# A change to a kernel

A Trainium2 kernel in Tile for eight cores. Each change is traced through the code before it is run; then its result is given, and at the end why.

## The inputs

From the reference program:

~~~python
kernel_name = 'mk_decoder_postln_d1_seqx_r4_f95a65'
~~~

The reference program's inputs, by name, type and shape, before any split over the cores:

~~~text
x: bfloat16 [4, 512, 256]
ctx_768: bfloat16 [4, 512, 192]
L0_attn_W_qkv: bfloat16 [3072, 256]
L0_attn_W_out: bfloat16 [256, 1024]
L0_attn_b_out: bfloat16 [256]
L0_xattn_w_q: bfloat16 [256, 1024]
L0_xattn_w_k: bfloat16 [192, 1024]
L0_xattn_w_v: bfloat16 [192, 1024]
L0_xattn_w_o: bfloat16 [1024, 256]
L0_xattn_b_o: bfloat16 [256]
L0_ffn_gate_w: bfloat16 [8, 256]
L0_ffn_gate_up_proj: bfloat16 [8, 256, 512]
L0_ffn_down_proj: bfloat16 [8, 256, 256]
~~~

## The kernel

This version passes the check below. Parts that the changes do not touch are left out, as marked.

~~~python
from concourse import mybir
import concourse.bass as bass
from concourse.masks import make_identity
A = mybir.AluOpType
AF = mybir.ActivationFunctionType
AX = mybir.AxisListType
f32, f16, bf = mybir.dt.float32, mybir.dt.float16, mybir.dt.bfloat16
i32 = mybir.dt.int32
# ... lines 9 to 15 stand in the diff
        "x": (("core_a", "core_b"), None, None),
        "ctx_768": (("core_a", "core_b"), None, None),
    }
class Buf:
    def __init__(self, ap):
        self.ap, self.writer, self.readers = ap, None, []
    def __getitem__(self, k):
        return self.ap[k]
class Plan:
    def __init__(self):
        self.ops = []
    def op(self, eng, cost, fn, r=(), w=(), lag=0.0, bias=0.0, alts=()):
        deps = set()
        for b in r:
            if b.writer is not None:
                deps.add(b.writer)
        for b in w:
            if b.writer is not None:
                deps.add(b.writer)
            deps.update(b.readers)
        i = len(self.ops)
        deps.discard(i)
        self.ops.append([[(eng, cost, fn)] + list(alts), deps, lag, bias])
        for b in w:
            b.writer, b.readers = i, []
        for b in r:
            b.readers.append(i)
        return i
    def issue(self):
# ... lines 45 to 52 left out
        for i in range(n - 1, -1, -1):
            alts, _, lag, bias = self.ops[i]
# ... lines 55 to 66 left out
        while len(order) < n:
# ... lines 68 to 74 left out
            t, _, e, _, _, _ = min(cand, key=lambda q: q[0])
# ... lines 76 to 87 left out
def kernel(tc, ins, outs):
# ... lines 89 to 92 left out
    V_, S_, P_, T_ = nc.vector, nc.scalar, nc.gpsimd, nc.tensor
    with tc.sbuf_pool(name="w", bufs=1) as wp, tc.psum_pool(name="ps", bufs=1) as pp:
# ... lines 95 to 97 left out
        def W(shape, name, dt=bf):
            return wp.tile(shape, dt, name=name)
        def B(shape, name, dt=bf):
            return Buf(W(shape, name, dt))
        def parts(t, n):
            return [Buf(t[:, k]) for k in range(n)]
        class Ring:
            def __init__(self, n, shape, name, dt, pool=None):
                self.b = [Buf((pool or wp).tile(shape, dt, name=f"{name}_{k}")) for k in range(n)]
                self.k = 0
            def get(self):
                self.k += 1
                return self.b[(self.k - 1) % len(self.b)]
        xq = B([128, 2, 256], "xq"); WoT = B([128, 8, 256], "WoT"); wq = B([128, 2, 1024], "wq"); wo = B([128, 8, 256], "wo")
        gwn = B([8, 256], "gwn"); gT = B([128, 2, 8], "gT"); bo1 = B([128, 256], "bo1"); bo2 = B([128, 256], "bo2")
        ident = W([128, 128], "ident"); ident16 = W([128, 128], "ident16", f16)
        make_identity(nc, ident16[:])
        make_identity(nc, ident[:])
        mz = W([128, 1], "mz", f32); nc.gpsimd.memset(mz[:], -Z0)
        eps = W([128, 1], "eps", f32); nc.gpsimd.memset(eps[:], 1e-5)
        mh = W([128, 1], "mh", f32); nc.gpsimd.memset(mh[:], -0.5)
        onesf = W([128, 128], "onesf", f32); nc.gpsimd.memset(onesf[:], 1.0)
        bones = W([128, 2], "bones")
        nc.gpsimd.memset(bones[:], 0.0)
        nc.gpsimd.memset(bones[0:64, 0:1], 1.0)
        nc.gpsimd.memset(bones[64:128, 1:2], 1.0)
        iota8 = W([128, 8, 8], "iota8", f32)
        for k in range(8):
            nc.gpsimd.memset(iota8[:, :, k:k + 1], float(k))
        sel = W([8, 8, 128], "sel", f16)
        nc.gpsimd.tensor_copy(sel[:], ident16[0:8, 0:8].rearrange("p (a o) -> p a o", o=1).broadcast_to([8, 8, 128]))
        KT = W([128, 8, 512], "KT", f32); QT = W([128, 8, 256], "QT", f32)
        V = W([128, 4, 16, 65], "V", f16); KT2 = W([128, 8, 512], "KT2", f16); V2 = W([128, 4, 16, 65], "V2", f16)
        nc.gpsimd.memset(V[:, :, :, 64:65], 1.0)
        nc.gpsimd.memset(V2[:, :, :, 64:65], 1.0)
# ... lines 133 to 167 stand in the diff
        rPT = Ring(2, [128, 8, 128], "pTs", f16, ptpool)
        early = early_cm.__enter__()
        def E(shape, name, dt=bf):
# ... lines 171 to 188 stand in the diff
        dma(.8, wk[:, 0, :], ins["L0_xattn_w_k"][0:128, :], wk)
        dma(.4, wk[64:128, 1, :], ins["L0_xattn_w_k"][128:192, :], wk1)
        dma(.8, wv[:, 0, :], ins["L0_xattn_w_v"][0:128, :], wv)
        dma(.4, wv[64:128, 1, :], ins["L0_xattn_w_v"][128:192, :], wv1)
        dma(.4, xq[:], x[0, bass.ds(half * 256, 256), :].rearrange("(k p) d -> p k d", p=128), xq)
        dma(.2, bo1[:], ins["L0_attn_b_out"].rearrange("(o d) -> o d", o=1).broadcast_to([128, 256]), bo1)
        dma(.2, bo2[:], ins["L0_xattn_b_o"].rearrange("(o d) -> o d", o=1).broadcast_to([128, 256]), bo2)
        dma(.1, gwn[:], ins["L0_ffn_gate_w"][:, :], gwn)
        dma(1.6, wq[:], ins["L0_xattn_w_q"].rearrange("(k p) e -> p k e", p=128), wq)
        dma(1.6, wo[:], ins["L0_xattn_w_o"].rearrange("(k p) d -> p k d", p=128), wo)
        early_users = [xT, xqT, wk, wv, wk1, wv1] + cTb + list(WTb.values())
        def mms(out, pairs):
            def go():
                for k, (l, r) in enumerate(pairs):
                    T_.matmul(out, lhsT=l, rhs=r, start=k == 0, stop=k == len(pairs) - 1)
            return go
        def copy_any(dst, src, eng, r, w, n=512):
# ... lines 206 to 248 stand in the diff
            op("V", .08, lambda: V_.tensor_tensor(ry[:], rj[:].bitcast(f32), rj[:].bitcast(f32), A.mult), r=[rj], w=[ry])
            op("V", .08, lambda: V_.tensor_tensor(ry[:], ry[:], vs[:], A.mult), r=[vs], w=[ry])
            op("V", .08, lambda: V_.tensor_scalar(ry[:], ry[:], -0.5, 1.5, A.mult, A.add), w=[ry])
            op("V", .08, lambda: V_.tensor_tensor(isg[:, :, hs], ry[:], rj[:].bitcast(f32), A.mult), r=[ry, rj], w=[isgb[hg]])
            op("V", .08, lambda: V_.scalar_tensor_tensor(nbias[:, :, hs], vs[:], -Z0 / 16, isg[:, :, hs], A.mult, A.mult), r=[vs, isgb[hg]], w=[nbb[hg]])
        def project_v():
            for tk in range(4):
                for hh in range(2):
                    ps = rTS.get()
                    op("T", .45, mms(ps[:], [(xT[:, k, tk * 128:(tk + 1) * 128], WT[:, k, 2048 + hh * 512:2560 + hh * 512]) for k in range(2)]), r=[xT, WTb["v"]], w=[ps])
                    op("A", .48, lambda ps=ps, tk=tk, hh=hh: S_.activation(V[:, tk, hh * 8:(hh + 1) * 8, 0:64], ps[:].rearrange("p (a b) -> p a b", a=8), AF.Relu), r=[ps], w=[Vb[tk][hh]], alts=[("V", .6, lambda ps=ps, tk=tk, hh=hh: V_.tensor_scalar(V[:, tk, hh * 8:(hh + 1) * 8, 0:64], ps[:].rearrange("p (a b) -> p a b", a=8), 0.0, None, A.max))])
        def context_kv():
            for blk in range(8):
                ps = rTS.get()
                op("T", .45, mms(ps[:], [(wk[:, 0, blk * 128:(blk + 1) * 128], cT[:, 0, :]), (wk[64:128, 1, blk * 128:(blk + 1) * 128], cT[64:128, 1, :])]), r=[wk, wk1] + cTb, w=[ps])
                copy_any(KT2[:, blk, :], ps[:], "A", [ps], [KT2b[blk]])
            for tk in range(4):
                for hh in range(2):
                    ps = rTS.get()
                    op("T", .45, mms(ps[:], [(cT[:, 0, tk * 128:(tk + 1) * 128], wv[:, 0, hh * 512:(hh + 1) * 512]), (cT[64:128, 1, tk * 128:(tk + 1) * 128], wv[64:128, 1, hh * 512:(hh + 1) * 512])]), r=[wv, wv1] + cTb, w=[ps])
                    copy_any(V2[:, tk, hh * 8:(hh + 1) * 8, 0:64], ps[:].rearrange("p (a b) -> p a b", a=8), "A", [ps], [V2b[tk][hh]])
            pg = rTS.get()
            pgb = pg.ap[:].bitcast(bf)
            def gt():
                for k in range(2):
                    T_.transpose(pgb[:, k * 8:(k + 1) * 8], gwn[:, k * 128:(k + 1) * 128], ident[0:8, 0:8])
            op("T", .1, gt, r=[gwn], w=[pg])
            op("V", .08, lambda: V_.tensor_copy(gT[:], pgb[:, 0:16].rearrange("p (a b) -> p a b", a=2)), r=[pg], w=[gT])
        def load_late():
            def go():
                early_cm.__exit__(None, None, None)
                late_box["cm"] = tc.sbuf_pool(name="late", bufs=1, reuse_waits="tile")
                late = late_box["cm"].__enter__()
                late_box["gup"] = late.tile([128, 8, 2, 512], bf, name="gup"); late_box["dwn"] = late.tile([128, 8, 2, 256], bf, name="dwn")
                nc.sync.dma_start(out=late_box["gup"][:], in_=ins["L0_ffn_gate_up_proj"].rearrange("e (k p) q -> p e k q", p=128))
                nc.sync.dma_start(out=late_box["dwn"][:], in_=ins["L0_ffn_down_proj"].rearrange("e (k p) q -> p e k q", p=128))
            op("D", 9.5, go, r=early_users, w=early_users + [moe_w], lag=1.7)
# ... lines 286 to 293 stand in the diff
                        hp = slice(o_ * 64, o_ * 64 + 64)
                        T_.matmul(ss[o_][:], lhsT=QT[hp, blk, isl], rhs=KT[hp, blk, :], start=True, stop=True)
# ... lines 296 to 302 stand in the diff
                       alts=[("A", .71, lambda T=T, S=S, sc=sc: S_.activation(T[:], S[:], AF.Identity, bias=mz[:], scale=sc)),
                             ("V", .4, lambda T=T, S=S, sc=sc: V_.tensor_scalar(T[:], S[:], sc, -Z0, A.mult, A.add))])
        thr_of = {}
        def search(it, hg):
            t = dp = g = None
            get = lambda n: sm[hg][n].get()
# ... lines 309 to 319 stand in the diff
                            extra = []
                        else:
                            extra.append(ex)
                    d = get("d"); t = get("t")
                    vop(lambda cs=cs, d=d: V_.tensor_scalar(d[:], cs[:], 0.5, 256 - 46.5, A.mult, A.add), [cs] + extra, d)
# ... lines 325 to 337 stand in the diff
                for hh in range(ND):
                    M = (rMb if last else rM)[hg].get()
                    T = T16[hg][hh]
                    if p == 0:
                        op("V", .202, lambda M=M, T=T: V_.tensor_scalar(M[:], T[:], 0.0, None, A.is_ge), r=[T], w=[M])
                    elif not last:
                        op("V", .263, lambda M=M, T=T, t=t, hh=hh: V_.tensor_scalar(M[:], T[:], t[:, hh:hh + 1], None, A.is_ge), r=[T, t], w=[M])
                    else:
                        op("V", .263, lambda M=M, T=T, t=t, hh=hh: V_.tensor_scalar(M[:], T[:], t[:, hh:hh + 1], -BIG, A.is_ge, A.mult), r=[T, t], w=[M])
                    idn = ident if last else ident16
                    op("T", .29, mms(cnt[:, hh, :], [(idn[:], M[:, k * 64:(k + 1) * 64]) for k in range(8)]), r=[M], w=[countb[hg][hh]])
                    if last:
                        Y = rY[hg].get()
# ... lines 351 to 358 stand in the diff
                vop(lambda c=c, d=d: V_.tensor_scalar(d[:], c[:], 46.5, None, A.subtract), [c], d)
                if p == 0:
                    t = get("t")
                    vop(lambda c=c, t=t: V_.tensor_scalar(t[:], c[:], 46.5, GAIN, A.subtract, A.mult), [c], t)
                else:
                    aw = get("aw"); dm = get("dm"); u = get("u"); pr = get("pr"); fl = get("fl"); gn = get("gn"); tn = get("t")
                    vop(lambda pr=pr, d=d, dp=dp: V_.tensor_tensor(pr[:], d[:], dp[:], A.mult), [d, dp], pr)
                    vop(lambda aw=aw, d=d: V_.tensor_tensor(aw[:], d[:], d[:], A.mult), [d], aw)
                    if p == 1:
                        vop(lambda fl=fl, pr=pr: V_.tensor_scalar(fl[:], pr[:], 0.0, -0.4 * GAIN, A.is_lt, A.mult), [pr], fl)
                        vop(lambda gn=gn, fl=fl: V_.tensor_scalar(gn[:], fl[:], GAIN, None, A.add), [fl], gn)
                    else:
                        vop(lambda fl=fl, pr=pr: V_.tensor_scalar(fl[:], pr[:], 0.0, -0.4, A.is_lt, A.mult), [pr], fl)
                        vop(lambda gn=gn, fl=fl, g=g: V_.scalar_tensor_tensor(gn[:], fl[:], 1.0, g[:], A.add, A.mult), [fl, g], gn)
                    vop(lambda dm=dm, aw=aw, d=d: V_.scalar_tensor_tensor(dm[:], aw[:], 16.0, d[:], A.is_gt, A.mult), [aw, d], dm)
                    vop(lambda u=u, dm=dm, gn=gn: V_.tensor_tensor(u[:], dm[:], gn[:], A.mult), [dm, gn], u)
                    vop(lambda tn=tn, t=t, u=u: V_.tensor_tensor(tn[:], t[:], u[:], A.add), [t, u], tn)
                    t = tn; g = gn
# ... lines 377 to 391 stand in the diff
                    p = rP.get()
                if hh % 2:
                    op("V", .663, lambda p=p, S=S, e=e, hh=hh: V_.scalar_tensor_tensor(p[:, hh % 2, :], S[:], th[:, hh:hh + 1], e[:], A.is_ge, A.mult), r=[S, th, e], w=[p])
                else:
                    mk = rMK.get()
                    op("V", .396, lambda mk=mk, S=S, hh=hh: V_.tensor_scalar(mk[:], S[:], th[:, hh:hh + 1], None, A.is_ge), r=[S, th], w=[mk])
                    op("P", 1.11, lambda p=p, mk=mk, e=e, hh=hh: P_.tensor_tensor(p[:, hh % 2, :], mk[:], e[:], A.mult), r=[mk, e], w=[p])
                if hh % 2 == 0:
# ... lines 400 to 431 stand in the diff
                tb[name] = Ring(n, shape, "t_" + name, dt)
            return tb[name].get()
        def transpose_cols(src, srcb, n, eng="A"):
            pt = rTS.get()
            ptv = pt.ap[:].bitcast(f16)
            def go():
                for k in range(n):
                    T_.transpose(ptv[:, k * 128:(k + 1) * 128], src[:, k * 128:(k + 1) * 128], ident16[:])
            op("T", .065 * n, go, r=srcb, w=[pt])
            dst = tl([128, n, 128], f"tc{n}", f16, 1 if n == 8 else 3)
            dv, sv = dst[:], ptv[:, 0:n * 128].rearrange("p (a b) -> p a b", a=n)
            op("A", .05 + n * .1075, lambda: S_.copy(dv, sv), r=[pt], w=[dst], alts=[("V", .07 + n * .066, lambda: V_.tensor_copy(dv, sv))])
            return dst
        def layernorm(r, o, o16=None):
            st = tl([128, 6], "st"); mv = tl([128, 2], "mv"); rs = tl([128, 1], "rs")
            op("V", .33, lambda: V_.bn_stats(st[:], r[:]), r=[r], w=[st])
            op("V", .08, lambda: V_.bn_aggr(mv[:], st[:]), r=[st], w=[mv])
            op("P", .15, lambda: P_.tensor_tensor(rs[:], mv[:, 1:2], eps[:], A.add), r=[mv], w=[rs])
            op("P", .5, lambda: P_.tensor_tensor(rs[:], rs[:], mh[:], A.pow), w=[rs])
            for d in ([o16] if o16 else []) + [o]:
                op("V", .33, lambda d=d: V_.tensor_scalar(d[:], r[:], mv[:, 0:1], rs[:], A.subtract, A.mult), r=[r, mv, rs], w=[d])
        def proj(w_, w, resid, name):
            po = rTO.get()
            ot = OTt[w_]
            op("T", 8 * .115, mms(po[:, 0:256], [(ot[:, k, :], w[:, k, :]) for k in range(8)]), r=OTb[w_] + [w], w=[po])
            r = tl([128, 256], name)
            op("V", .34, lambda: V_.tensor_tensor(r[:], po[:, 0:256], resid[:], A.add), r=[po, resid], w=[r])
            return r
        def tail(it):
            xb = tl([128, 256], "xb")
            op("P", .63, lambda: P_.tensor_tensor(xb[:], xq[:, it, :], bo1[:], A.add), r=[xq, bo1], w=[xb])
            r1 = proj(0, WoT, xb, "r1")
            x1 = tl([128, 256], "x1")
            x1b = tl([128, 256], "x1b", f16)
            layernorm(r1, x1, x1b)
            xr = tl([128, 256], "xr")
            op("P", .63, lambda: P_.tensor_tensor(xr[:], x1[:], bo2[:], A.add), r=[x1, bo2], w=[xr])
            x1T = transpose_cols(x1b.ap, [x1b], 2)
            Q2 = tl([128, 8, 128], "Q2", f16); q2b = tl_parts.setdefault("Q2", [Buf(None), Buf(None)])
            for b4 in range(2):
                ps = rTS.get()
                def q2mm(ps=ps, b4=b4):
                    for b in range(4):
                        blk = b4 * 4 + b
# ... lines 476 to 482 stand in the diff
                def s2(s=s, h=h, hp=hp):
                    for j in range(4):
                        T_.matmul(s[:, j * 128:(j + 1) * 128], lhsT=KT2[hp, h // 2, j * 128:(j + 1) * 128], rhs=Q2[hp, h // 2, :], start=True, stop=True)
# ... lines 486 to 497 stand in the diff
            layernorm(r2, x2, x2b)
            x2l = tl([128, 256], "x2l", f16)
            op("V", .33, lambda: V_.tensor_tensor(x2l[:], x2[:], x2b[:], A.subtract), r=[x2, x2b], w=[x2l])
            x2T = transpose_cols(x2b.ap, [x2b], 2)
            x2lT = transpose_cols(x2l.ap, [x2l], 2)
            pr_ = rTO.get()
            op("T", .15, mms(pr_[:, 0:8], [(a_[:, k, :], gT[:, k, :]) for a_ in (x2T, x2lT) for k in range(2)]), r=[x2T, x2lT, gT], w=[pr_])
            t8 = tl([128, 8], "t8"); nm = tl([128, 1], "nm"); pe = tl([128, 8], "pe"); z = tl([128, 1], "z")
            rt = tl([128, 8], "rt"); den = tl([128, 1], "den"); rt16 = tl([128, 8], "rt16", f16)
            def vop(fn, r, w):
                op("V", .077, fn, r=r, w=[w])
            vop(lambda: V_.max(t8[:], pr_[:, 0:8]), [pr_], t8)
            vop(lambda: V_.tensor_scalar(nm[:], t8[:, 0:1], -1.0, None, A.mult), [t8], nm)
            op("A", .3, lambda: S_.activation(pe[:], pr_[:, 0:8], AF.Exp, bias=nm[:], accum_out=z[:]), r=[pr_, nm], w=[pe, z])
            vop(lambda: V_.scalar_tensor_tensor(rt[:], pr_[:, 0:8], t8[:, 1:2], pe[:], A.is_ge, A.mult), [pr_, t8, pe], rt)
            vop(lambda: V_.tensor_reduce(den[:], rt[:], AX.X, A.add), [rt], den)
            vop(lambda: V_.scalar_tensor_tensor(z[:], z[:], 1e-9, den[:], A.mult, A.add), [den], z)
            vop(lambda: V_.scalar_tensor_tensor(den[:], z[:], 1e-9, den[:], A.mult, A.add), [z], den)
            vop(lambda: V_.reciprocal(den[:], den[:]), [], den)
            vop(lambda: V_.tensor_scalar(rt16[:], rt[:], den[:], 0.5, A.mult, A.mult), [rt, den], rt16)
# ... lines 518 to 520 left out
            op("V", .15, lambda: V_.tensor_copy(rT[:], ptr.ap[:].bitcast(f16)[0:8, 0:128]), r=[ptr], w=[rT])
            R = tl([128, 8, 128], "R", f16); rb = tl_parts.setdefault("R", [Buf(None), Buf(None)])
# ... lines 523 to 530 left out
            for e_ in range(8):
                xs = tl([128, 2, 128], "xs", f16, 3)
                op("P", .63, lambda xs=xs, e_=e_: P_.tensor_tensor(xs[:], x2T[:], R[:, e_:e_ + 1, :].broadcast_to([128, 2, 128]), A.mult), r=[x2T, rb[e_ // 4]], w=[xs],
                   alts=[("V", .2, lambda xs=xs, e_=e_: V_.tensor_tensor(xs[:], x2T[:], R[:, e_:e_ + 1, :].broadcast_to([128, 2, 128]), A.mult))])
                ps = rTS.get()
                def gu(ps=ps, e_=e_, b0=0, rhs=x2T):
                    gup = late_box["gup"]
                    for b in range(b0, b0 + 2):
                        mms(ps[:, b * 128:(b + 1) * 128], [(gup[:, e_, k, b * 128:(b + 1) * 128], rhs[:, k, :]) for k in range(2)])()
                gb = Buf(None); ub = Buf(None)
                op("T", .26, gu, r=[x2T, moe_w], w=[ps, gb])
                op("T", .26, lambda gu=gu, xs=xs: gu(b0=2, rhs=xs), r=[xs, moe_w, gb], w=[ub])
                th = tl([128, 256], "th", f32, 2)
                op("A", .265, lambda th=th, ps=ps: S_.activation(th[:], ps[:, 0:256], AF.Tanh, scale=0.5), r=[ps, gb], w=[th])
                hg = tl([128, 256], "hg", f16, 2)
                op("V", .335, lambda hg=hg, th=th, ps=ps: V_.scalar_tensor_tensor(hg[:], th[:], 1.0, ps[:, 0:256], A.add, A.mult), r=[th, ps], w=[hg])
                hh = tl([128, 2, 128], "hh", f16, 2)
                op("V", .335, lambda hg=hg, hh=hh, ps=ps: V_.tensor_tensor(hh[:], hg[:].rearrange("p (a b) -> p a b", a=2), ps[:, 256:512].rearrange("p (a b) -> p a b", a=2), A.mult), r=[hg, ps, ub], w=[hh])
                def dn(hh=hh, e_=e_):
                    for k in range(2):
                        T_.matmul(pd[:, 0:256], lhsT=hh[:, k, :], rhs=late_box["dwn"][:, e_, k, :], start=e_ == 0 and k == 0, stop=e_ == 7 and k == 1)
                op("T", .24, dn, r=[hh, moe_w], w=[pd])
            acc = tl([128, 256], "acc")
            op("V", .34, lambda: V_.tensor_tensor(acc[:], pd[:, 0:256], x2[:], A.add), r=[pd, x2], w=[acc])
# ... lines 555 to 585 stand in the diff
            def ps_s(dt=f32, n=512):
                return bank()[:, 0:n]
            def ps_t(dt=bf, n=1024):
                return bank()[:].bitcast(dt)
            def ps_o(n=512):
                psn[0] += 1
                return banks[4 + psn[0] % 2][:, 0:n]
            def evict(dst, src):
                nc.scalar.copy(dst, src)
            class sb:
                wide_ = [b_.ap for g_ in S32 for b_ in g_]
                half_ = [b_.ap for g_ in T16 for b_ in g_]
# ... lines 598 to 609 left out
                def tile(cls, shape, dt, name, tag=None, bufs=1):
                    n = 1
                    for q_ in shape[1:]:
                        n *= q_
                    if name not in cls.held:
                        cls.held[name] = [0, [cls.place(n, dt) for _ in range(2 if name == "tc2" else 1)]]
                    h_ = cls.held[name]
                    h_[0] += 1
                    v_ = h_[1][h_[0] % len(h_[1])]
                    return v_ if len(shape) == 2 else v_.rearrange("p (a b) -> p a b", a=shape[1])
            def transpose_cols(src, n):
                pt = ps_t(f16)
# ... lines 622 to 635 left out
            def norm_heads(O, po, h0):
                rc = sb.tile([128, 4, 1], f32, name="rc")
                nc.vector.reciprocal(rc[:], po[:, :, 64:65])
                nc.vector.tensor_tensor(O[:, h0 * 64:(h0 + 4) * 64].rearrange("p (a b) -> p a b", a=4), po[:, :, 0:64], rc[:].broadcast_to([128, 4, 64]), A.mult)
            def proj(O, w, resid):
                OT = transpose_cols(O, 8)
                po = ps_o(256)
# ... lines 643 to 647 left out
            for it in range(2):
# ... lines 649 to 651 left out
                O = sb.tile([128, 1024], f16, name="O")
                for h in range(16):
# ... lines 654 to 657 left out
                    sg = sb.tile([128, 512], f32, name="sg")
                    nc.scalar.copy(sf[:], s[:])
                    m8 = sb.tile([128, 7, 8], f32, name="m8")
# ... lines 661 to 672 left out
                    pT = transpose_cols(p, 4)
                    if h % 4 == 0:
                        po = ps_o(260).rearrange("p (a b) -> p a b", a=4)
# ... lines 676 to 687 left out
                for b4 in range(2):
                    ps = ps_s()
                    for b in range(4):
                        blk = b4 * 4 + b
# ... lines 692 to 694 left out
                O2 = sb.tile([128, 1024], f16, name="O2")
                for h in range(16):
# ... lines 697 to 704 left out
                    pT = transpose_cols(e, 4)
                    if h % 4 == 0:
                        po = ps_o(260).rearrange("p (a b) -> p a b", a=4)
# ... lines 708 to 749 left out
                    hg = sb.tile([128, 256], f32, name="hg")
                    nc.vector.scalar_tensor_tensor(hg[:], th[:], 1.0, ps[:, 0:256], A.add, A.mult)
                    hh = sb.tile([128, 2, 128], f16, name="hh")
# ... lines 753 to 762 left out
        for c0, lo, hi in ((0, -0.5, 7.5), (32, 2.0 ** -15, 0.125), (64, 1e-30, 1e30)):
            op("V", .1, lambda c0=c0, lo=lo: V_.tensor_scalar(ok[:, c0:c0 + 32], chk[:, c0:c0 + 32], lo, None, A.is_ge), r=chk_users, w=[okb])
            op("V", .1, lambda c0=c0, hi=hi: V_.scalar_tensor_tensor(ok[:, c0:c0 + 32], chk[:, c0:c0 + 32], hi, ok[:, c0:c0 + 32], A.is_le, A.mult), r=chk_users, w=[okb])
        pf = rO.get()
        op("T", .2, lambda: T_.matmul(pf[0:1, 0:96], lhsT=onesf[:, 0:1], rhs=ok[:], start=True, stop=True), r=[okb], w=[pf])
        op("V", .2, lambda: V_.tensor_reduce(fsum[:], pf[0:1, 0:96], AX.X, A.add), r=[pf], w=[fsum])
        op("V", .1, lambda: V_.tensor_scalar(flag[:, 0:1], fsum[:], 128 * 96 - 0.5, None, A.is_lt), r=[fsum], w=[flag])
# ... lines 770 to 776 left out
        with tc.sbuf_pool(name="ev", bufs=1) as evp:
            every = evp.tile([128, 2, 8, 256], bf, name="every")
            with tc.collective(replica_groups=[list(range(8))], shared_outs=[every[:]], sems=1) as cc:
                (recv,) = cc.sems
                for it in range(2):
                    cc.remote_dma_broadcast_einops(every[:, it], yt[it][:], remote_sem=recv, repeat="R p f -> S p R f")
# ... lines 783 to 785 left out
~~~

## The check

Each version is built for the chip and then run in the instruction-level simulator with its race detector on. The run must end, and the outputs must be finite and agree with the reference within bounds. A version can fail by a data race, a semaphore race, a deadlock, NaN or inf, wrong values, a read of memory that it has not written, or a refusal by the build. The simulator fills memory that was never written with NaN and refuses most reads of bytes that still belong to an earlier tile. Tile gives a tile its slot at its first write; tiles of one tag take their slots in the order in which the code first writes them, while other ready work may be reordered; a deadlock over slots is found when the kernel is built. The race detector takes semaphore waits and drains, with what follows from them, as order. Queue order serves between TensorE's matmuls and transposes, except in the row-tile case below; on another engine it does not order a compute instruction's write after an earlier compute instruction's read, whatever the distance. It also counts as data races, when nothing orders them, two engines on one PSUM bank and 32-partition quadrant, reads included; two matmuls from different row tiles of one tiling mode into one bank and quadrant; and two Pool instructions in which different Q7 cores both read or both write the same 16 partitions, the cores being counted from each operand's start partition. A wait on an engine's compute instruction covers its earlier compute instructions. Most reads of SBUF or PSUM bytes last written under another tensor's name are refused, padding included.

## Change 1, to the kernel above

~~~diff
--- before.py
+++ after.py
@@ -9,7 +9,8 @@
 Z0 = 1.3316
 GAIN = 1.0 / 88
 NPASS = 7
-ACT_HEADS = 2
+GROUPS = ((0, 6), (6, 6), (12, 4))
+ACT_HEADS = (2, 2, 1)
 BIG = 2.0 ** 100
 def input_shard_spec():
     return {
@@ -133,35 +134,35 @@
         KTb = parts(KT, 8); QTb = parts(QT, 8); KT2b = parts(KT2, 8)
         Vb = [[Buf(None) for _ in range(2)] for _ in range(4)]; V2b = [[Buf(None) for _ in range(2)] for _ in range(4)]
         krhs = W([128, 8, 2], "krhs", f32); nc.gpsimd.memset(krhs[:], 0.0)
-        rS = Ring(2, [128, 512], "pS", f32, pp)
-        counts = [pp.tile([128, 8, 64], f32, name=f"cnt{k}") for k in range(2)]
+        rS = Ring(3, [128, 512], "pS", f32, pp)
+        counts = [pp.tile([128, 8, 64], f32, name=f"cnt{k}") for k in range(3)]
         countb = [parts(c, 8) for c in counts]
-        rTS = Ring(2, [128, 512], "pT", f32, pp)
+        rTS = rS
         rO = Ring(1, [128, 512], "pO", f32, pp)
         rTO = Ring(1, [128, 512], "pTO", f32, pp)
-        S32 = [[B([128, 512], f"S32_{g}_{k}", f32) for k in range(8)] for g in range(2)]
-        T16 = [[B([128, 512], f"T16_{g}_{k}", f16) for k in range(8)] for g in range(2)]
-        rM = [Ring(3, [128, 512], f"M{g}", f16) for g in range(2)]
-        rMb = [Ring(2, [128, 512], f"Mb{g}", bf) for g in range(2)]
-        rY = [Ring(1, [128, 512], f"Y{g}", f32) for g in range(2)]
-        rE = [Ring(2, [128, 512], f"e{g}", f16) for g in range(2)]
+        NG = len(GROUPS)
+        S32 = [[B([128, 512], f"S32_{g}_{k}", f32) for k in range(GROUPS[g][1])] for g in range(NG)]
+        T16 = [[B([128, 512], f"T16_{g}_{k}", f16) for k in range(GROUPS[g][1])] for g in range(NG)]
+        rM = [Ring(2, [128, 512], f"M{g}", f16) for g in range(NG)]
+        rMb = [Ring((2, 2, 1)[g], [128, 512], f"Mb{g}", bf) for g in range(NG)]
+        rY = [Ring(1, [128, 512], f"Y{g}", f32) for g in range(NG)]
+        rE = [Ring((2, 2, 1)[g], [128, 512], f"e{g}", f16) for g in range(NG)]
         rMK = Ring(2, [128, 512], "mk", f16)
         rJ = Ring(1, [128, 512], "junk", f16)
         rP = Ring(2, [128, 2, 512], "p", f16)
-        Ob = [[Buf(None) for _ in range(4)] for _ in range(2)]
-        Ot = [W([128, 1024], f"O_{k}", f16) for k in range(2)]
-        rE2 = Ring(3, [128, 4, 128], "e2", bf)
-        sm = [{n: Ring(3, [128, 8], f"{n}{g}", f32) for n in ("c", "d", "t", "aw", "dm", "u", "pr", "fl", "gn", "nt", "sg")} for g in range(2)]
-        m8 = [W([128, 8, 8], f"m8_{g}", f32) for g in range(2)]; m8b = [parts(m, 8) for m in m8]
-        oh = [B([128, 8, 8], f"oh_{g}", f32) for g in range(2)]
-        thr = [Ring(2, [128, 8], f"thr{g}", f32) for g in range(2)]
+        rOb = [Ring(2, [128, 128], f"O{k}", f16) for k in range(2)]
+        rE2 = Ring(3, [128, 4, 128], "ex", bf)
+        sm = [{n: Ring(3, [128, GROUPS[g][1]], f"{n}{g}", f32) for n in ("c", "d", "t", "aw", "dm", "u", "pr", "fl", "gn", "nt", "sg")} for g in range(NG)]
+        m8 = [W([128, GROUPS[g][1], 8], f"m8_{g}", f32) for g in range(NG)]; m8b = [parts(m8[g], GROUPS[g][1]) for g in range(NG)]
+        oh = [B([128, GROUPS[g][1], 8], f"oh_{g}", f32) for g in range(NG)]
+        thr = [Ring(2, [128, GROUPS[g][1]], f"thr{g}", f32) for g in range(NG)]
         chk = W([128, 96], "chk", f32)
-        qi = [[Buf(chk[:, (it * 2 + g) * 8:(it * 2 + g) * 8 + 8]) for g in range(2)] for it in range(2)]
+        qi = [[Buf(chk[:, it * 16 + h0:it * 16 + h0 + n]) for h0, n in GROUPS] for it in range(2)]
         rcs = [[Buf(chk[:, 32 + w_ * 32 + it * 16:48 + w_ * 32 + it * 16]) for it in range(2)] for w_ in range(2)]
         chk_users = [b_ for l_ in qi for b_ in l_]
-        k2s = [B([128, 8], f"k2s{g}", f32) for g in range(2)]
-        isg = W([128, 2, 16], "isg", f32); isgb = [Buf(None), Buf(None)]
-        nbias = W([128, 2, 16], "nbias", f32); nbb = [Buf(None), Buf(None)]
+        k2s = [B([128, GROUPS[g][1]], f"k2s{g}", f32) for g in range(NG)]
+        isg = W([128, 2, 16], "isg", f32); isgb = [Buf(None) for _ in GROUPS]
+        nbias = W([128, 2, 16], "nbias", f32); nbb = [Buf(None) for _ in GROUPS]
         yt = [B([128, 256], f"y{it}") for it in range(2)]
         ptp = tc.sbuf_pool(name="ptp", bufs=1)
         ptpool = ptp.__enter__()
@@ -171,18 +172,18 @@
             return Buf(early.tile(shape, dt, name=name))
         xT = E([128, 2, 512], "xT"); xqT = E([128, 2, 256], "xqT"); cT = E([128, 2, 512], "cT"); cTb = [Buf(None), Buf(None)]
         WT = early.tile([128, 2, 3072], bf, name="WT")
-        WTb = {n: Buf(None) for n in ("k0", "q0", "k1", "q1", "v")}
+        WTb = {n: Buf(None) for n in ("k0", "q0", "k1", "q1", "k2", "q2", "v")}
         wk = E([128, 2, 1024], "wk"); wv = E([128, 2, 1024], "wv"); wk1 = Buf(None); wv1 = Buf(None)
         Wqkv = ins["L0_attn_W_qkv"]
         def dma(cost, out, in_, w, tr=False):
             f = nc.sync.dma_start_transpose if tr else nc.sync.dma_start
             op("D", cost, lambda: f(out=out, in_=in_), w=[w], lag=1.7, bias=1000.0)
         def wt(n, a, b):
-            dma(1.2 if b - a == 512 else 2.1, WT[:, :, a:b], Wqkv[a:b, :], WTb[n], True)
+            dma(.3 + (b - a) * .00175, WT[:, :, a:b], Wqkv[a:b, :], WTb[n], True)
         dma(1.2, xT[:], x[0, :, :], xT, True)
-        wt("k0", 1024, 1536)
+        wt("k0", 1024, 1408)
         dma(1.1, xqT[:], x[0, bass.ds(half * 256, 256), :], xqT, True)
-        wt("q0", 0, 512); wt("k1", 1536, 2048); wt("q1", 512, 1024); wt("v", 2048, 3072)
+        wt("q0", 0, 384); wt("k1", 1408, 1792); wt("q1", 384, 768); wt("k2", 1792, 2048); wt("q2", 768, 1024); wt("v", 2048, 3072)
         for k in range(2):
             dma(1.1, cT[:, k, :], ctx[0, :, k * 64:k * 64 + 128], cTb[k], True)
         dma(1.9, WoT[:], ins["L0_attn_W_out"][:, :], WoT, True)
@@ -206,43 +207,46 @@
             op("A", .05 + n * .84e-3, lambda: S_.copy(dst, src), r=r, w=w, alts=[("V", .07 + n * 1.04e-3, lambda: V_.tensor_copy(dst, src))])
         def project_qk(hg):
             kn, qn = WTb[f"k{hg}"], WTb[f"q{hg}"]
-            bs = slice(hg * 4, hg * 4 + 4)
+            h0, nh = GROUPS[hg]
+            b0, nb = h0 // 2, nh // 2
+            bs = slice(b0, b0 + nb)
             q2 = S32[hg][0]; kk = S32[hg][1]
             q2v = q2.ap[:].bitcast(bf).rearrange("p (a b) -> p a b", a=4)
-            kkv = kk.ap[:, 0:256].rearrange("p (a b) -> p a b", a=4)
-            for b in range(4):
-                blk = hg * 4 + b
+            kkv = kk.ap[:, 0:nb * 64].rearrange("p (a b) -> p a b", a=nb)
+            for b in range(nb):
+                blk = b0 + b
                 ps = rS.get()
                 op("T", .45, mms(ps[:], [(WT[:, k, 1024 + blk * 128:1152 + blk * 128], xT[:, k, :]) for k in range(2)]), r=[kn, xT], w=[ps])
-                copy_any(KT[:, blk, :], ps[:], "AV"[b % 2], [ps], [KTb[blk]])
-            op("A", .3, lambda: S_.activation(kkv, KT[:, bs, 0:64], AF.Square), r=KTb[hg * 4:hg * 4 + 4], w=[kk])
-            for b2 in range(2):
+                copy_any(KT[:, blk, :], ps[:], "A", [ps], [KTb[blk]])
+            op("A", .3, lambda: S_.activation(kkv, KT[:, bs, 0:64], AF.Square), r=KTb[bs], w=[kk])
+            for b2 in range(0, nb, 2):
                 ps = rTS.get()
-                def qmm(ps=ps, b2=b2):
-                    for h in range(2):
-                        blk = hg * 4 + b2 * 2 + h
+                m = min(2, nb - b2)
+                def qmm(ps=ps, b2=b2, m=m):
+                    for h in range(m):
+                        blk = b0 + b2 + h
                         mms(ps[:, h * 256:(h + 1) * 256], [(WT[:, k, blk * 128:(blk + 1) * 128], xqT[:, k, :]) for k in range(2)])()
-                op("T", .45, qmm, r=[qn, xqT], w=[ps])
-                pv = ps[:].rearrange("p (a b) -> p a b", a=2)
-                b0 = hg * 4 + b2 * 2
-                op("A", .48, lambda pv=pv, b2=b2: S_.activation(q2v[:, b2 * 2:b2 * 2 + 2, :], pv, AF.Square), r=[ps], w=[q2])
-                copy_any(QT[:, b0:b0 + 2, :], pv, "V", [ps], QTb[b0:b0 + 2])
+                op("T", .23 * m, qmm, r=[qn, xqT], w=[ps])
+                pv = ps[:, 0:m * 256].rearrange("p (a b) -> p a b", a=m)
+                op("A", .05 + m * .22, lambda pv=pv, b2=b2, m=m: S_.activation(q2v[:, b2:b2 + m, :], pv, AF.Square), r=[ps], w=[q2])
+                copy_any(QT[:, b0 + b2:b0 + b2 + m, :], pv, "V", [ps], QTb[b0 + b2:b0 + b2 + m], 256 * m)
             kr = Buf(None)
-            op("V", .33, lambda: V_.tensor_reduce(krhs[0:64, bs, 0], kkv[0:64], AX.X, A.add), r=[kk], w=[kr])
-            op("V", .33, lambda: V_.tensor_reduce(krhs[64:128, bs, 1], kkv[64:128], AX.X, A.add), r=[kk], w=[kr])
+            op("V", .1 + .065 * nb, lambda: V_.tensor_reduce(krhs[0:64, bs, 0], kkv[0:64], AX.X, A.add), r=[kk], w=[kr])
+            op("V", .1 + .065 * nb, lambda: V_.tensor_reduce(krhs[64:128, bs, 1], kkv[64:128], AX.X, A.add), r=[kk], w=[kr])
             pk = rTO.get()
             def stat():
-                T_.matmul(pk[:, 0:8], lhsT=onesf[:], rhs=krhs[:, bs, :].rearrange("p a b -> p (a b)"), start=True, stop=True)
+                T_.matmul(pk[:, 0:nh], lhsT=onesf[:], rhs=krhs[:, bs, :].rearrange("p a b -> p (a b)"), start=True, stop=True)
                 for it in range(2):
-                    for b in range(4):
-                        T_.matmul(pk[:, 8 + it * 8 + b * 2:10 + it * 8 + b * 2], lhsT=q2v[:, b, it * 128:(it + 1) * 128], rhs=bones[:], start=True, stop=True)
+                    for b in range(nb):
+                        c_ = 8 + it * 8 + b * 2
+                        T_.matmul(pk[:, c_:c_ + 2], lhsT=q2v[:, b, it * 128:(it + 1) * 128], rhs=bones[:], start=True, stop=True)
             op("T", .7, stat, r=[kr, q2], w=[pk])
             ks = k2s[hg]
-            vs = B([128, 2, 8], f"vs{hg}", f32); ri = B([128, 2, 8], f"ri{hg}", i32); rj = B([128, 2, 8], f"rj{hg}", i32); ry = B([128, 2, 8], f"ry{hg}", f32)
-            hs = slice(hg * 8, hg * 8 + 8)
-            op("V", .08, lambda: V_.tensor_scalar(ks[:], pk[:, 0:8], 1.0 / 4096, 1e-20, A.mult, A.add), r=[pk], w=[ks])
+            vs = B([128, 2, nh], f"vs{hg}", f32); ri = B([128, 2, nh], f"ri{hg}", i32); rj = B([128, 2, nh], f"rj{hg}", i32); ry = B([128, 2, nh], f"ry{hg}", f32)
+            hs = slice(h0, h0 + nh)
+            op("V", .08, lambda: V_.tensor_scalar(ks[:], pk[:, 0:nh], 1.0 / 4096, 1e-20, A.mult, A.add), r=[pk], w=[ks])
             for it in range(2):
-                op("V", .08, lambda it=it: V_.tensor_tensor(vs[:, it, :], pk[:, 8 + it * 8:16 + it * 8], ks[:], A.mult), r=[pk, ks], w=[vs])
+                op("V", .08, lambda it=it: V_.tensor_tensor(vs[:, it, :], pk[:, 8 + it * 8:8 + it * 8 + nh], ks[:], A.mult), r=[pk, ks], w=[vs])
             op("V", .08, lambda: V_.tensor_scalar(vs[:], vs[:], 1e-20, None, A.add), w=[vs])
             op("V", .08, lambda: V_.tensor_scalar(ri[:], vs[:].bitcast(i32), 1, None, A.logical_shift_right), r=[vs], w=[ri])
             op("V", .08, lambda: V_.tensor_scalar(rj[:], ri[:], -1.0, 1597463007.0, A.mult, A.add), r=[ri], w=[rj])
@@ -286,8 +290,8 @@
         moe_w = Buf(None)
         def prep(it, hg):
             isl = slice(it * 128, (it + 1) * 128)
-            for h2 in range(4):
-                blk = hg * 4 + h2
+            for h2 in range(GROUPS[hg][1] // 2):
+                blk = GROUPS[hg][0] // 2 + h2
                 ss = [rS.get(), rS.get()]
                 def smm(ss=ss, blk=blk):
                     for o_ in range(2):
@@ -296,7 +300,7 @@
                 op("T", 1.07, smm, r=[QTb[blk], KTb[blk]], w=ss)
                 for o_ in range(2):
                     hh = h2 * 2 + o_
-                    h = hg * 8 + hh
+                    h = GROUPS[hg][0] + hh
                     copy_any(S32[hg][hh][:], ss[o_][:], "A", [ss[o_]], [S32[hg][hh]])
                     T, S, sc = T16[hg][hh], S32[hg][hh], isg[:, it, h:h + 1]
                     op("P", .66, lambda T=T, S=S, sc=sc: P_.tensor_scalar(T[:], S[:], sc, -Z0, A.mult, A.add), r=[S, isgb[hg]], w=[T],
@@ -309,11 +313,12 @@
             def vop(fn, r, w):
                 op("V", .077, fn, r=r, w=[w])
             cnt = counts[hg]
+            NH = GROUPS[hg][1]
             for p in range(NPASS):
                 last = p == NPASS - 1
                 if p == 0 and it == 1:
                     cs = get("c")
-                    for hh in range(8):
+                    for hh in range(NH):
                         j = rJ.get(); T = T16[hg][hh]
                         op("A", .71, lambda j=j, T=T, hh=hh, cs=cs: S_.activation(j[:], T[:], AF.Sign, accum_out=cs[:, hh:hh + 1]), r=[T], w=[j, cs] if hh == 0 else [j, (ex := Buf(None))])
                         if hh == 0:
@@ -325,13 +330,13 @@
                     vop(lambda t=t, d=d: V_.tensor_scalar(t[:], d[:], GAIN, None, A.mult), [d], t)
                     dp = d
                     continue
-                ND = 8 - ACT_HEADS if 0 < p and not last else 8
+                ND = NH - ACT_HEADS[hg] if 0 < p and not last else NH
                 c = get("c")
                 cx = []
-                if ND < 8:
+                if ND < NH:
                     nt = get("nt"); sg_ = get("sg")
                     vop(lambda nt=nt, t=t: V_.tensor_scalar(nt[:], t[:], -1.0, None, A.mult), [t], nt)
-                    for hh in range(ND, 8):
+                    for hh in range(ND, NH):
                         j = rJ.get(); T = T16[hg][hh]; ex = Buf(None)
                         op("A", .8, lambda j=j, T=T, hh=hh, nt=nt, sg_=sg_: S_.activation(j[:], T[:], AF.Sign, bias=nt[:, hh:hh + 1], accum_out=sg_[:, hh:hh + 1]), r=[T, nt], w=[j, sg_ if hh == ND else ex])
                         cx.append(sg_ if hh == ND else ex)
@@ -351,8 +356,8 @@
                         op("P", 1.11, lambda Y=Y, M=M, hh=hh: P_.tensor_tensor(Y[:], S32[hg][hh][:], M[:], A.add), r=[S32[hg][hh], M], w=[Y])
                         op("V", .602, lambda Y=Y, hh=hh: V_.max(m8[hg][:, hh, :], Y[:]), r=[Y], w=[m8b[hg][hh]])
                 op("V", .075 * ND, lambda c=c, ND=ND: V_.tensor_reduce(c[:, 0:ND], cnt[:, 0:ND, :], AX.X, A.add), r=countb[hg][0:ND], w=[c])
-                if ND < 8:
-                    vop(lambda c=c, sg_=sg_, ND=ND: V_.tensor_scalar(c[:, ND:8], sg_[:, ND:8], 0.5, 256.0, A.mult, A.add), cx, c)
+                if ND < NH:
+                    vop(lambda c=c, sg_=sg_, ND=ND: V_.tensor_scalar(c[:, ND:NH], sg_[:, ND:NH], 0.5, 256.0, A.mult, A.add), cx, c)
                 if last:
                     break
                 d = get("d")
@@ -377,15 +382,14 @@
                 dp = d
             q = qi[it][hg]; o8 = oh[hg]; th = thr[hg].get()
             vop(lambda: V_.tensor_scalar(q[:], c[:], 1.0 / BIG, 50.0, A.mult, A.add), [c], q)
-            op("V", .13, lambda: V_.tensor_tensor(o8[:], iota8[:], q[:].rearrange("p (a o) -> p a o", o=1).broadcast_to([128, 8, 8]), A.is_equal), r=[q], w=[o8])
+            op("V", .13, lambda: V_.tensor_tensor(o8[:], iota8[:, 0:NH, :], q[:].rearrange("p (a o) -> p a o", o=1).broadcast_to([128, NH, 8]), A.is_equal), r=[q], w=[o8])
             op("V", .13, lambda: V_.tensor_tensor(o8[:], o8[:], m8[hg][:], A.mult), r=m8b[hg], w=[o8])
             op("V", .13, lambda: V_.tensor_reduce(th[:], o8[:], AX.X, A.add), r=[o8], w=[th])
             thr_of[it, hg] = th
         def attend(it, hg):
             th = thr_of[it, hg]
-            po = None
-            for hh in range(8):
-                h = hg * 8 + hh
+            for hh in range(GROUPS[hg][1]):
+                h = GROUPS[hg][0] + hh
                 e = rE[hg].get(); S = S32[hg][hh]
                 op("A", .613, lambda e=e, S=S, h=h: S_.activation(e[:], S[:], AF.Exp, bias=nbias[:, it, h:h + 1], scale=1.0 / 16), r=[S, nbb[hg]], w=[e])
                 if hh % 2 == 0:
@@ -400,32 +404,29 @@
                     continue
                 pT = rPT.get()
                 op("D", 1.2, lambda p=p, pT=pT: nc.sync.dma_start_transpose(out=pT[:], in_=p[:].rearrange("p a b -> p (a b)")), r=[p], w=[pT], lag=1.7)
-                for h in (h - 1, h):
-                    if h % 4 == 0:
-                        po = rO.get()
-                    pov = po.ap[:, 0:260].rearrange("p (a b) -> p a b", a=4)
-                    op("T", .16, mms(pov[:, h % 4, :], [(pT[:, (h % 2) * 4 + j, :], V[:, j, h, :]) for j in range(4)]), r=[pT] + [Vb[j][hg] for j in range(4)], w=[po])
-                    if h % 4 == 3:
-                        norm_heads(it, 0, Ot[it], pov, po, h - 3, Ob[it][h // 4])
-        def norm_heads(it, w_, O, pov, po, h0, ob):
+                po = rO.get()
+                pov = po.ap[:, 0:130].rearrange("p (a b) -> p a b", a=2)
+                def av(pov=pov, pT=pT, h=h):
+                    for k in range(2):
+                        mms(pov[:, k, :], [(pT[:, k * 4 + j, :], V[:, j, h - 1 + k, :]) for j in range(4)])()
+                op("T", .32, av, r=[pT] + [Vb[j][h // 8] for j in range(4)], w=[po])
+                norm_heads(it, 0, pov, po, h - 1)
+        def norm_heads(it, w_, pov, po, h0):
             c0 = 32 + w_ * 32 + it * 16 + h0
             rc = Buf(None)
             chk_users.append(rc)
-            rcv = chk[:, c0:c0 + 4].rearrange("p (a o) -> p a o", o=1)
-            op("V", .09, lambda: V_.reciprocal(rcv, pov[:, :, 64:65]), r=[po], w=[rc])
-            op("V", .34, lambda: V_.tensor_tensor(O[:, h0 * 64:(h0 + 4) * 64].rearrange("p (a b) -> p a b", a=4), pov[:, :, 0:64], rcv.broadcast_to([128, 4, 64]), A.mult), r=[po, rc], w=[ob])
+            rcv = chk[:, c0:c0 + 2].rearrange("p (a o) -> p a o", o=1)
+            ob = rOb[w_].get()
+            op("V", .08, lambda: V_.reciprocal(rcv, pov[:, :, 64:65]), r=[po], w=[rc])
+            op("V", .21, lambda: V_.tensor_tensor(ob[:].rearrange("p (a b) -> p a b", a=2), pov[:, :, 0:64], rcv.broadcast_to([128, 2, 64]), A.mult), r=[po, rc], w=[ob])
             ot, otb = OTt[w_], OTb[w_]
-            k0 = h0 // 2
             pt = rTS.get()
-            ptv = pt.ap[:].bitcast(f16)
-            def go():
-                for k in range(2):
-                    T_.transpose(ptv[:, k * 128:(k + 1) * 128], O[:, (k0 + k) * 128:(k0 + k + 1) * 128], ident16[:])
-            op("T", .13, go, r=[ob], w=[pt])
-            dv, sv = ot[:, k0:k0 + 2, :], ptv[:, 0:256].rearrange("p (a b) -> p a b", a=2)
-            op("A", .265, lambda: S_.copy(dv, sv), r=[pt], w=[otb[h0 // 4]], alts=[("V", .2, lambda: V_.tensor_copy(dv, sv))])
+            ptv = pt.ap[:].bitcast(f16)[:, 0:128]
+            op("T", .07, lambda: T_.transpose(ptv, ob[:], ident16[:]), r=[ob], w=[pt])
+            dv = ot[:, h0 // 2, :]
+            op("A", .16, lambda: S_.copy(dv, ptv), r=[pt], w=[otb[h0 // 2]], alts=[("V", .14, lambda: V_.tensor_copy(dv, ptv))])
         OTt = [W([128, 8, 128], f"OT{k}", f16) for k in range(2)]
-        OTb = [[Buf(None) for _ in range(4)] for _ in range(2)]
+        OTb = [[Buf(None) for _ in range(8)] for _ in range(2)]
         tb = {}
         def tl(shape, name, dt=f32, n=1):
             if name not in tb:
@@ -476,7 +477,6 @@
                         mms(ps[:, b * 128:(b + 1) * 128], [(wq[:, k, blk * 128:(blk + 1) * 128], x1T[:, k, :]) for k in range(2)])()
                 op("T", .5, q2mm, r=[wq, x1T], w=[ps])
                 copy_any(Q2[:, b4 * 4:b4 * 4 + 4, :], ps[:].rearrange("p (a b) -> p a b", a=4), "AV"[b4], [ps], [q2b[b4]])
-            O2 = tl([128, 1024], "O2", f16); o2b = tl_parts.setdefault("O2", [Buf(None) for _ in range(4)])
             for h in range(16):
                 hp = slice((h % 2) * 64, (h % 2) * 64 + 64)
                 s = rTS.get()
@@ -486,12 +486,12 @@
                 op("T", .24, s2, r=[KT2b[h // 2], q2b[h // 8]], w=[s])
                 e = rE2.get()
                 op("A", .478, lambda e=e, s=s: S_.activation(e[:], s[:].rearrange("p (a b) -> p a b", a=4), AF.Exp, scale=1.0 / 8), r=[s], w=[e])
-                if h % 4 == 0:
+                if h % 2 == 0:
                     po = rTO.get()
-                pov = po.ap[:, 0:260].rearrange("p (a b) -> p a b", a=4)
-                op("T", .16, mms(pov[:, h % 4, :], [(e[:, j, :], V2[:, j, h, :]) for j in range(4)]), r=[e] + [V2b[j][h // 8] for j in range(4)], w=[po])
-                if h % 4 == 3:
-                    norm_heads(it, 1, O2, pov, po, h - 3, o2b[h // 4])
+                pov = po.ap[:, 0:130].rearrange("p (a b) -> p a b", a=2)
+                op("T", .16, mms(pov[:, h % 2, :], [(e[:, j, :], V2[:, j, h, :]) for j in range(4)]), r=[e] + [V2b[j][h // 8] for j in range(4)], w=[po])
+                if h % 2:
+                    norm_heads(it, 1, pov, po, h - 1)
             r2 = proj(1, wo, xr, "r2")
             x2 = tl([128, 256], "x2")
             x2b = tl([128, 256], "x2b", f16)
@@ -555,31 +555,39 @@
             layernorm(acc, yt[it])
         tl_parts = {}
         wide = Ring(0, None, None, None)
-        wide.b = rTS.b + rS.b
-        project_qk(0)
-        prep(0, 0)
-        project_qk(1)
-        prep(0, 1)
+        wideo = Ring(0, None, None, None)
+        def widen():
+            extra = []
+            for g in range(NG):
+                b_ = Buf(counts[g][:].rearrange("p a b -> p (a b)"))
+                b_.readers = sorted({i_ for c_ in countb[g] for i_ in c_.readers + [c_.writer] if i_ is not None})
+                extra.append(b_)
+            wide.b = rS.b + extra[0:2]
+            wideo.b = rTO.b + extra[2:3]
+        for g in range(NG):
+            project_qk(g)
+            prep(0, g)
         project_v()
-        search(0, 0)
-        search(0, 1)
-        attend(0, 0)
-        prep(1, 0)
-        attend(0, 1)
-        prep(1, 1)
+        for g in range(NG):
+            search(0, g)
+        for g in range(NG):
+            attend(0, g)
+            prep(1, g)
         context_kv()
         load_late()
         tail(0)
-        search(1, 0)
-        search(1, 1)
-        attend(1, 0)
-        attend(1, 1)
+        for g in range(NG):
+            search(1, g)
+        for g in range(NG):
+            attend(1, g)
+        widen()
         rTS = wide
+        rTO = wideo
         tail(1)
         def exact():
             gup, dwn = late_box["gup"], late_box["dwn"]
             psn = [0]
-            banks = [b_.ap for r_ in (rS, rTS, rO, rTO) for b_ in r_.b]
+            banks = [b_.ap for b_ in rS.b] + [counts[0][:].rearrange("p a b -> p (a b)"), rO.b[0].ap, rTO.b[0].ap]
             def bank():
                 psn[0] += 1
                 return banks[psn[0] % 4]
~~~

### Trace

1. The diff in order.
- Heads split as `GROUPS` (0,6), (6,6), (12,4); `ACT_HEADS` is a tuple.
- PSUM: `rS` 2→3 banks, `counts` 2→3, `rTS` aliases `rS`.
- Per-group tiles and rings are resized; `Ot` is replaced by `rOb`; `rE2` is named "ex".
- `chk` views, `isgb`, `nbb`; `WTb` gains k2/q2; the weight transposes are cut at new columns.
- `project_qk`, `prep`, `search` and `attend` use group bounds.
- `norm_heads` works on two heads, `OTb` has 8 parts, `O2` goes.
- `widen` adds count banks for `tail(1)`; the `exact` bank list changes.

2. PSUM capacity. `rS` 3, `counts` 3 at 8*64*4 = 2048 bytes each, `rO` 1, `rTO` 1: 8 banks. The old sum 2+2+2+1+1 was also 8. It fits exactly.

3. Do tile names collide? `Ring` names tiles `f"{name}_{k}"`. Group 2 of `rE` yields "e2_0", which the old `rE2` name would have produced, but `rE2` is now "ex". `rOb` gives "O0_0" and "O1_0", distinct from the removed "O_0". `tl` prefixes "t_", while `sm` gives "t2_0". No duplicate is seen.

4. Weight columns. Group 1 has h0=6, so b0=3, nb=3: blocks 3, 4, 5. K columns are 1024+384=1408 to 1792, the `k1` load. Q columns 384 to 768 are `q1`. Group 2 blocks 6, 7: K 1792 to 2048, Q 768 to 1024. Group 0 ends at 1408 and 384. Every matmul reads columns its named buffer covers. Row counts 384 and 256 are multiples of 16 and the dtype is 2-byte, as the Trainium skill's DMA page asks of a transpose. All come from `nc.sync`, one stream.

5. `project_qk` shapes. For nb=3, b2 is 0 then 2, with m = 2 then 1; `ps[:, 0:256]` is viewed with a=1 on the last trip. `q2v` has four blocks of 256 and three are written; `stat` reads b in 0..2. `kkv` is [128,3,64]. `krhs[:, bs, :]` has 6 columns, matching `pk[:, 0:6]`. The second part uses columns 8..13 and 16..21; `vs` reads `8+it*8` with nh=6. Could `b0` be rebound under the deferred `qmm`? The old reassignment in the loop is gone, so `b0` stays h0//2, and `m` and `b2` are defaults.

6. `prep` with three rotating banks. Pair 0 takes banks 0,1; pair 1 takes 2,0; pair 2 takes 1,2. Bank 0 is now written from row tile 0 and later from row tile 64 (`hp` for `o_`=1). Is that a row-tile race? The second write carries `w=ss`, hence a dependency on the copy `copy_any(S32[hg][hh][:], ss[o_][:], "A", ...)`, and that copy waited for the first matmul. TensorE waits for the copy, so the order follows through a wait and not queue order. Inside one pair the two row tiles hit different banks. In `tail`, `s2` fills one bank per head and the `AF.Exp` read separates successive users in the same way.

7. Does any user of the shared ring lose a held bank? `prep` takes two and nothing else is requested before its op. `norm_heads` takes one while `po` lives in `rO` or `rTO`. In `tail`, `s` is consumed by the exp before `norm_heads` calls `get`. Expert `ps` is finished by the `hh` op before the next `get`. Each later write depends on recorded readers.

8. `search`, group 0. NH=6; for p 1..5, ND=4: `countb[hg][0:4]` is reduced into `c[:, 0:4]` and `sg_[:, 4:6]` fills `c[:, 4:6]`. Group 2: ND=3, columns 3:4. On p=0 with it=0 and on p=6, ND=NH and all are reduced. With it=1, p=0, `cs` receives all NH accumulators. `t`, `d` and `c` are [128,NH], so no unwritten column enters the full-width operations. `o8` is [128,NH,8], matching `iota8[:, 0:NH, :]` and `m8`.

9. `chk` coverage. `qi` covers it*16 + (0:6, 6:12, 12:16), so 0..31. `norm_heads` writes `c0:c0+2` for h0 = 0, 2, ..., 14, both w_ and both it: 32..95. All 96 columns are written before `ok`; the new `rc` buffers append to `chk_users`. No NaN source remains.

10. `attend`. The last head pair has h=15: `V[:, j, 14+k, :]` with `pT[:, k*4+j, :]`; the even head used the lower four slots before too. `Vb[j][h // 8]` for pair (6,7) gives 0, for (8,9) gives 1; no pair straddles 8. `po` columns 0..129 are all written by the two four-matmul groups, each closed before the next `start` clears the bank bits, a rule of the Trainium skill's PSUM page. The two matmul groups share one row tile.

11. `norm_heads`. `ob` is f16 [128,128], transposed by `ident16` into an f16 view of 128 columns; the copy fills `ot[:, h0 // 2, :]`. Indices 0..7 fill `OT`, and `proj` reads `OTb[w_]`, all eight. For it=1 the writes depend on `proj` of `tail(0)`. `rOb` reuse after two pairs depends on the transpose reader.

12. `widen`. It is called after `search(1, g)`, so `countb` holds its final reader and writer indices. Each new Buf has `writer` None and those indices as `readers`; its first use in `tail(1)` is a PSUM write with `w=`, which takes them all. `wideo` is built from the old `rTO.b` before `rTO = wideo`. `tail` and `proj` look `rTO` up at call time. The view keeps the same count tile, so no foreign name is read.

13. `exact` banks: three `rS`, one `counts` view, `rO`, `rTO`. `banks[psn % 4]` stays in the first four and `banks[4 + psn % 2]` takes the last two, disjoint. The views are [128,512] and accept `[:, 0:n]` and `bitcast`. `wide_` and `half_` still have 6+6+4 = 16 entries. Lines 598 to 609 are left out; whether they name a removed tile is not printed.

14. Space per partition. `rMb` +1024, `rY` +2048, `rE` +1024, `rM` 0, `Ot` −4096, `rOb` +1024, `O2` −2048. If small tiles pad to 32 bytes, `sm` adds 1056 and vs/ri/rj/ry, thr and k2s about 352. The net is about +384 bytes, and negative without padding. The full total cannot be formed, but the growth is small.

15. Pool lifetime. `early_users` takes `list(WTb.values())`, so `k2` and `q2` are included before the early pool is closed and reused.

16. No fault was found. The riskiest new access is the count bank reused by `tail(1)`, closed by `b_.readers = sorted(...)` with writers included; next is row-tile rotation over three banks, closed by the copy dependency. The remaining doubt is a tight space total or an unseen line of `exact`. A pass is forecast.

Verdict before the run: it passes the check (chance of passing: 83 in 100).

### Result

The version passed the check.

## Why change 1 passed

A near version deadlocked:

~~~text
concourse.bass_interp.DeadlockException: Deadlock detected!
Tile e2_0_222 (needed by I-2301, InstActivation from kernel.py::488) is waiting for a slot of tag 'e2_0' (without tag= or offset=, a tile's tag is its name) of pool 'w' (bufs=1); all of that tag's slots are held by e2_0_211.
If the tiles on a line above must be live at the same time, raise bufs= for their tag or give some of them another tag.
Core 0, ins I-2307, InstActivation from kernel.py::341 deadlocked waiting for instruction I-2301, InstActivation from kernel.py::488 to start in instruction I-2307
[cut]
~~~

From that version to this one:

~~~diff
--- before.py
+++ after.py
@@ -145,12 +145,12 @@
         T16 = [[B([128, 512], f"T16_{g}_{k}", f16) for k in range(GROUPS[g][1])] for g in range(NG)]
         rM = [Ring(2, [128, 512], f"M{g}", f16) for g in range(NG)]
-        rMb = [Ring(2, [128, 512], f"Mb{g}", bf) for g in range(NG)]
+        rMb = [Ring((2, 2, 1)[g], [128, 512], f"Mb{g}", bf) for g in range(NG)]
         rY = [Ring(1, [128, 512], f"Y{g}", f32) for g in range(NG)]
-        rE = [Ring(2, [128, 512], f"e{g}", f16) for g in range(NG)]
+        rE = [Ring((2, 2, 1)[g], [128, 512], f"e{g}", f16) for g in range(NG)]
         rMK = Ring(2, [128, 512], "mk", f16)
         rJ = Ring(1, [128, 512], "junk", f16)
         rP = Ring(2, [128, 2, 512], "p", f16)
         rOb = [Ring(2, [128, 128], f"O{k}", f16) for k in range(2)]
-        rE2 = Ring(3, [128, 4, 128], "e2", bf)
+        rE2 = Ring(3, [128, 4, 128], "ex", bf)
         sm = [{n: Ring(3, [128, GROUPS[g][1]], f"{n}{g}", f32) for n in ("c", "d", "t", "aw", "dm", "u", "pr", "fl", "gn", "nt", "sg")} for g in range(NG)]
         m8 = [W([128, GROUPS[g][1], 8], f"m8_{g}", f32) for g in range(NG)]; m8b = [parts(m8[g], GROUPS[g][1]) for g in range(NG)]
@@ -588,5 +588,5 @@
             gup, dwn = late_box["gup"], late_box["dwn"]
             psn = [0]
-            banks = [b_.ap for r_ in (rS, rTS, rO, rTO) for b_ in r_.b]
+            banks = [b_.ap for b_ in rS.b] + [counts[0][:].rearrange("p a b -> p (a b)"), rO.b[0].ap, rTO.b[0].ap]
             def bank():
                 psn[0] += 1
~~~

Two rings could easily have shared a name. `Ring` names its tiles `f"{name}_{k}"`, and the tiles of these two rings sit in pool `w`, where `bufs=1`. With `NG` = 3, `f"e{g}"` gives group 2 the tile "e2_0". The cross-attention ring would give the same name if it were still called "e2". The line that keeps them apart is `rE2 = Ring(3, [128, 4, 128], "ex", bf)`.

The near version had both. Its message gives the deciding rule: without `tag=` or `offset=`, a tile's tag is its name, and `e2_0_211` held the only slot of `e2_0` while `e2_0_222` waited. Eleven tiles later fits the printed creation order: e2_0, e2_1, two mk, one junk, two p, four O, then the second e2_0. So 211 is likely group 2's exp tile and 222 the `rE2` tile.

`attend(1, 2)` still uses the first tile after `tail(0)` has asked for the second. I-2301 is likely the Exp in `tail`, and I-2307 the Sign activation in `search`. That Sign waits behind the Exp, so the release never comes. Before the change there were two groups, giving only e0 and e1, so "e2" was free. The smaller `rMb` and `rE` rings would not have separated the names: "e2_0" would have stayed.

On a chip. No chip run of this version is shown, and a pass in the simulator leaves that open.

The trace in hindsight. Step 3 decided it: it saw that group 2 yields "e2_0" and that "ex" avoids it.

Step 6 is false in "Pair 0 takes banks 0,1; pair 1 takes 2,0; pair 2 takes 1,2". `project_qk(0)` has already taken five banks (three K, two Q), so the pairs of `prep(0, 0)` take 2,0, then 1,2, then 0,1. The dependency on the copy still closes the row-tile question.

Step 14 is false in "about 352" and "+384". Padded to 32 bytes, vs/ri/rj/ry add 128, thr 64 and k2s 32: 224. With 1056 and the −1024 of the large tiles the net is +256.

Step 13 left lines 598 to 609 open. The pass settles for this build the space doubt and that no unseen line broke it.

To carry over. When a loop over groups gains a group and tile names are formed from the group number, list the generated names against every other name in the same pool; with `bufs=1`, two live tiles of one name can deadlock the build.
